# A change to a kernel

A Trainium2 kernel in raw Bass. Each change is traced through the code before it is run; then its result is given, and at the end why.

## The inputs

From the reference program:

~~~python
kernel_name = 'mk_vit_tower_postln_d2_tok_img1024_r4_194d34'
~~~

The reference program's inputs, by name, type and shape:

~~~text
x: float32 [8, 256, 64, 2]
L0_tok_log_dt: float32 [256]
L0_tok_inv_A_real: float32 [256, 64]
L0_tok_A_imag: float32 [256, 64]
L0_tok_B_ri: float32 [256, 64, 2]
L0_attn_Wqkv: float32 [256, 768]
L0_attn_Wout: float32 [256, 256]
L0_attn_head_scales: float32 [8]
L0_attn_head_dirs: float32 [8, 3]
L0_ffn_ln_g: float32 [256]
L0_ffn_ln_b: float32 [256]
L0_ffn_wq: float32 [256, 256]
L0_ffn_wk: float32 [256, 256]
L0_ffn_wv: float32 [256, 256]
L0_ffn_wo: float32 [256, 256]
L0_ffn_gate_w: float32 [8, 256]
L0_ffn_w1: float32 [8, 256, 1024]
L0_ffn_b1: float32 [8, 1024]
L0_ffn_w2: float32 [8, 1024, 256]
L0_ffn_b2: float32 [8, 256]
L1_attn_Wq: float32 [256, 128]
L1_attn_Wk: float32 [256, 128]
L1_attn_Wv: float32 [256, 256]
L1_attn_Wgk1: float32 [256, 16]
L1_attn_Wgk2: float32 [16, 128]
L1_attn_bgk2: float32 [128]
L1_attn_Wg: float32 [256, 256]
L1_attn_Wo: float32 [256, 256]
L1_attn_gw: float32 [64]
L1_ffn_W1: float32 [8, 256, 1024]
L1_ffn_b1: float32 [8, 1024]
L1_ffn_W2: float32 [8, 1024, 256]
L1_ffn_b2: float32 [8, 256]
L1_ffn_Wg: float32 [256, 8]
L1_ffn_bg: float32 [8]
~~~

## The kernel

This version passes the check below. Parts that the changes do not touch are left out, as marked.

~~~python
import numpy as np
from contextlib import ExitStack
import concourse.bass as bass
from concourse import mybir
fp32 = mybir.dt.float32
f32r = mybir.dt.float32r
bf16 = mybir.dt.bfloat16
i32 = mybir.dt.int32
u32 = mybir.dt.uint32
ALU = mybir.AluOpType
ACT = mybir.ActivationFunctionType
AX = mybir.AxisListType
P = 128
B, T, D = 8, 256, 256
# ... lines 15 to 18 left out
class Counted:
    def __init__(self, eng, sem):
        self.eng, self.sem, self.n = eng, sem, 0
    def mark(self, ins):
        self.n += 1
        ins.then_inc(self.sem, 1)
        return ins
    def step(self, ins):
        self.mark(ins)
        self.eng.wait_ge(self.sem, self.n)
    def sync(self):
        if self.n:
            self.eng.wait_ge(self.sem, self.n)
class Weights:
    def __init__(self, nc, ctx, whole, io):
        def sb(name, shape):
            return ctx.enter_context(nc.sbuf_tensor(name, shape, fp32))
        def rows_view(ap):
            return ap.rearrange("(c p) n -> p c n", p=P)
        self.loaded = whole.enter_context(nc.semaphore("weights_loaded"))
# ... lines 39 to 50 left out
        def w_in(dst, src):
            self.loads.append((dst, src))
# ... lines 53 to 57 left out
        for dst, n in ((self.wq1, "wq"), (self.wk1, "wk"), (self.wv1, "wv"), (self.wo1, "wo")):
            w_in(dst[:, :, :], rows_view(io[f"L0_ffn_{n}"]))
# ... lines 60 to 71 left out
def s4_tokens(nc, ctx, whole, x, log_dt, inv_a_real, a_imag, b_ri, h0, ident, xs, weights):
    CH, HF, NB, NA = B, T // P, 64, 4
    HP, NG = P, 4
    GT = HP // NG
    M = CH * NA
    J = P // M
    TI = GT // J
    def sb(name, shape, dt=fp32):
        return ctx.enter_context(nc.sbuf_tensor(name, shape, dt))
    xin = sb("s4_x", [P, HF, CH, N_STATE, 2])
    bin_ = sb("s4_b", [P, HF, N_STATE, 2])
    ea = sb("s4_ea", [P, 2 + HF * N_STATE])
    ex = [sb(f"s4_ex{i}", [P, 2 + HF * N_STATE]) for i in range(3)]
    exi = sb("s4_exi", [P, 2 + HF * N_STATE], i32)
    aim = sb("s4_aim", [P, HF, N_STATE])
    q = [sb(f"s4_q{i}", [P, HF, N_STATE]) for i in range(5)]
    da = sb("s4_da", [P, 2, HF, N_STATE])
    cb = sb("s4_cb", [P, 2, CH, HF, N_STATE])
    ct = [sb(f"s4_ct{i}", [P, HF, CH, N_STATE]) for i in range(2)]
    dat = sb("s4_dat", [P, 2, HP])
    cbt = sb("s4_cbt", [P, 2, CH, HP])
    pw = [sb(f"s4_pw{i}", [P, 2, GT, NB]) for i in range(2)]
    cs = [sb(f"s4_cs{i}", [P, 2, GT, CH, NA]) for i in range(2)]
# ... lines 95 to 104 stand in the diff
    loaded, x_loaded, zeroed, doubled = (sem(f"s4_{n}") for n in ("loaded", "x_loaded", "zeroed", "doubled"))
# ... lines 106 to 111 stand in the diff
    NT = 2 + 2 * CH
    xr, xi = xin[:, :, :, :, 0], xin[:, :, :, :, 1]
    shape = [P, HF, CH, N_STATE]
    br, bi = (bin_[:, :, :, i].unsqueeze(2).to_broadcast(shape) for i in range(2))
    def cb_part(i):
        return cb[:, i].rearrange("p c f n -> p f c n")
    def cmul(v, s, temps, dst, src, d, n):
        shp = [P, GT] + n
        dr, di = d[:, 0, :], d[:, 1, :]
        for _ in n:
            dr, di = dr.unsqueeze(len(dr.shape)), di.unsqueeze(len(di.shape))
        dr, di = dr.to_broadcast(shp), di.to_broadcast(shp)
        size = 1
        for k in n:
            size *= k
        u, w = ([t[:, i, :, 0:size] for i in range(2)] for t in temps)
        if len(n) > 1:
            u = [z.rearrange("p t (a c) -> p t a c", a=n[0]) for z in u]
            w = [z.rearrange("p t (a c) -> p t a c", a=n[0]) for z in w]
        s.mark(v.tensor_tensor(u[0], src[0], dr, ALU.mult))
        s.mark(v.tensor_tensor(w[0], src[1], di, ALU.mult))
        s.mark(v.tensor_tensor(u[1], src[0], di, ALU.mult))
# ... lines 134 to 139 stand in the diff
            sp.dma_start(ea[:, 0:HF], log_dt).then_inc(loaded, 16)
            sp.dma_start(ea[:, HF:].rearrange("p (f n) -> p f n", f=HF),
                         inv_a_real.rearrange("(f p) n -> p f n", p=P)).then_inc(loaded, 16)
            sp.dma_start(aim[:, :, :], a_imag.rearrange("(f p) n -> p f n", p=P)).then_inc(loaded, 16)
            sp.dma_start(bin_[:, :, :, :], b_ri.rearrange("(f p) n r -> p f n r", p=P)).then_inc(loaded, 16)
            for f in range(HF):
                sp.dma_start(xin[:, f].rearrange("p c n r -> p c (n r)"),
                             x[:, f * P:(f + 1) * P].rearrange("c p n r -> p c (n r)")).then_inc(x_loaded, 16)
            for dst, src in weights.loads:
                sp.dma_start(dst, src).then_inc(weights.loaded, 16)
            for n in range(HF * NG):
                g, f = n // HF, n % HF
                sp.wait_ge(copied, n + 1)
                for j in range(J):
                    t0 = f * P + g * GT + j * TI
                    sp.dma_start(h0[t0:t0 + TI].rearrange("t c (a b) -> (c a) t b", b=NB),
                                 out[n % 4][j * M:(j + 1) * M, :, :]).then_inc(stored[n % 4], 16)
            for k in range(4):
                sp.wait_ge(stored[k], 16 * J * NG * HF // 4)
        @block.gpsimd
        def _(pool):
            nc.gpsimd.memset(ident[:, :], 0.0).then_inc(constants, 1)
            pool.wait_ge(constants, 1)
            nc.gpsimd.affine_select(out=ident[:, :], in_=ident[:, :], compare_op=ALU.not_equal, fill=1.0,
                                    base=0, pattern=[[-1, P]], channel_multiplier=1).then_inc(constants, 1)
            g_ = nc.gpsimd
            s = Counted(pool, psteps)
            pool.wait_ge(loaded, 16 * NLOAD)
            g_.tensor_scalar(bin_[:, :, :, :], bin_[:, :, :, :], 2.0, None, ALU.mult).then_inc(doubled, 1)
            pool.wait_ge(doubled, 1)
            pool.wait_ge(x_loaded, 16 * HF)
            s.mark(g_.tensor_tensor(cb_part(0), xr, br, ALU.mult))
            s.step(g_.tensor_tensor(ct[0][:, :, :, :], xi, bi, ALU.mult))
            g_.tensor_tensor(cb_part(0), cb_part(0), ct[0][:, :, :, :], ALU.subtract).then_inc(prepared, 1)
            nc.gpsimd.memset(zero[:, :], 0.0).then_inc(constants, 1)
            pool.wait_ge(constants, 3)
# ... lines 176 to 190 stand in the diff
                     [cg[:, i, :, :, 0:2] for i in range(2)], dk[7][:, :, tok], [CH, 2])
                pool.sem_inc(strides, 1)
            pool.wait_ge(zeroed, 16)
        @block.vector
        def _(dve):
            s = Counted(dve, steps)
            v = nc.vector
            dve.wait_ge(loaded, 16 * NLOAD)
            y, r, kf = ex
# ... lines 200 to 210 left out
            for f in range(HF):
                s.mark(v.tensor_scalar(a[:, f, :], ea[:, HF + f * N_STATE:HF + (f + 1) * N_STATE],
                                       ea[:, f:f + 1], -0.5, ALU.mult, ALU.mult))
                s.mark(v.tensor_scalar(b[:, f, :], aim[:, f, :], ea[:, f:f + 1], 0.5, ALU.mult, ALU.mult))
            s.sync()
            s.mark(v.tensor_tensor(m[:, :, :], b[:, :, :], b[:, :, :], ALU.mult))
            s.step(v.tensor_scalar(dn[:, :, :], a[:, :, :], -1.0, 1.0, ALU.mult, ALU.add))
            s.mark(v.tensor_tensor(dn[:, :, :], dn[:, :, :], dn[:, :, :], ALU.mult))
            s.step(v.tensor_tensor(w[:, :, :], a[:, :, :], a[:, :, :], ALU.mult))
            s.mark(v.tensor_tensor(dn[:, :, :], dn[:, :, :], m[:, :, :], ALU.add))
            s.step(v.tensor_tensor(w[:, :, :], w[:, :, :], m[:, :, :], ALU.add))
            s.mark(v.reciprocal(dn[:, :, :], dn[:, :, :]))
            s.step(v.tensor_scalar(w[:, :, :], w[:, :, :], -1.0, 1.0, ALU.mult, ALU.add))
            s.mark(v.tensor_tensor(da[:, 0, :, :], w[:, :, :], dn[:, :, :], ALU.mult))
            s.mark(v.scalar_tensor_tensor(da[:, 1, :, :], b[:, :, :], 2.0, dn[:, :, :], ALU.mult, ALU.mult))
            dve.wait_ge(doubled, 1)
            dve.wait_ge(x_loaded, 16 * HF)
            s.mark(v.tensor_tensor(cb_part(1), xr, bi, ALU.mult))
            s.step(v.tensor_tensor(ct[1][:, :, :, :], xi, br, ALU.mult))
# ... lines 230 to 253 stand in the diff
            for k in range(5):
                act.wait_ge(transposed, k + 1)
                for i in range(4 if k < 4 else 2):
                    n = 4 * k + i
# ... lines 258 to 278 stand in the diff
            pe.wait_ge(prepared, 2)
            pe.wait_ge(constants, 2)
            for n in range(NT):
                src = cb[:, n // CH, n % CH] if n < 2 * CH else da[:, n - 2 * CH]
                last = nc.tensor.transpose(ps[n // 4][:, (n % 4) * P:(n % 4 + 1) * P],
                                           src.rearrange("p f n -> p (f n)"), ident[:, :])
                if n % 4 == 3 or n == NT - 1:
                    last.then_inc(transposed, 1)
            pe.wait_ge(columns, 5)
# ... lines 288 to 293 stand in the diff
                            t = j * TI + i
                            for f in range(HF):
# ... lines 296 to 302 stand in the diff
class Signals:
    def __init__(self, nc, ctx, prefix):
        self.nc, self.ctx, self.prefix, self.all = nc, ctx, prefix, {}
    def __call__(self, name):
        if name not in self.all:
            self.all[name] = self.ctx.enter_context(self.nc.semaphore(f"{self.prefix}_{name}"))
        return self.all[name]
    def runs(self):
        numbers = sorted(x.num for x in self.all.values())
        starts = [n for n in numbers if n - 1 not in numbers]
# ... lines 313 to 322 left out
NTB = 4
# ... lines 324 to 328 left out
ST_LAG = 5
AV_LAG = ST_LAG + 1
MT_LAG = 1
PT_RING = 6
class Unit:
    def __init__(self, kind, pair, local, index, first):
# ... lines 335 to 345 left out
        self.group = index // 8
        self.third = (2 * pair + self.bb) % 3
        self.ends_group = local % 8 == 7
        self.ends_quad = local % self.quad == self.quad - 1
        self.first = first
class Plan:
# ... lines 352 to 383 left out
    def __init__(self):
        self.units, self.slots = [], []
        self.base, self.start = {}, {}
        work = {"x": [], "a": [], "b": []}
        for item in self.X_ORDER:
# ... lines 389 to 393 left out
            self.base[kind, pair], self.start[kind, pair] = len(self.units), len(self.slots)
            for local in range(0, 16 if kind == "X0" else 64, 2):
                two = [Unit(kind, pair, local + i, len(self.units) + i, self.base[kind, pair]) for i in range(2)]
# ... lines 397 to 400 left out
        for unit in self.units:
            unit.step = quads
            quads += unit.ends_quad
# ... lines 404 to 413 left out
    def needs(self, work):
# ... lines 415 to 418 left out
        for p in range(PAIRS):
# ... lines 420 to 422 left out
            after("X0", p, 7 + AV_LAG + 2, "Y2", p, 0)
            after("X1", p, 31 + AV_LAG + 2, "Y1a", p, 0)
            after("Y2", p - 1, 0, "X0", p, 1 + AV_LAG + 2)
            after("Y1a", p - 1, 0, "X1", p, 1 + AV_LAG + 2)
            if p >= 2:
                after("X0", p - 1 - (p == 2), 7 + ST_LAG, "Y3", p, 1)
                after("X0", p - 1 - (p == 2), 7 + AV_LAG, "Y3", p, 5)
            after("Y1b", p - 3, 24, "Y2", p, 6)
            after("X1", p - 1, 15 + AV_LAG, "Y2", p, 11)
            after("X1", p - 1, 31 + ST_LAG, "Y2s", p, 0)
        after("X0", 1, 7 + AV_LAG, "Y1a", 0, 0)
# ... lines 434 to 492 left out
    def last(self, slot, lag):
        two = self.two(slot, lag)
        return two[1] if two else None
# ... lines 496 to 527 left out
def main_loop(nc, ctx, whole, io, h0, x3, ident, weights):
    plan = Plan()
    uses = BankUses(plan.tickets)
    def sb(name, shape, dt=fp32, c=ctx):
        return c.enter_context(nc.sbuf_tensor(name, shape, dt))
# ... lines 533 to 537 left out
    onesr = sb("onesr", [P, T])
# ... lines 539 to 551 left out
    q1, k1 = sb("q1", [P, 2, 8, T], f32r), sb("k1", [P, 2, 8, T], f32r)
    v1 = sb("v1", [P, 3, 2, D])
    vpad = sb("vpad", [P, 2, 2, 8, 32])
    pt = [sb(f"pt{i}", [P, 2, 2 * T]) for i in range(PT_RING // 2)]
    acc = [sb(f"acc{i}", [P, T]) for i in range(2)]
    mx = sb("mx", [P, 2, 3, 8])
    mx_hl = sb("mx_hl", [P, 2, 2, P], f32r)
    mrow = sb("mrow", [P, 2, T], f32r)
# ... lines 560 to 568 left out
    dr = sb("dr", [P, 2])
    nat = {k: sb("nat_" + k, [P, 2, TOK], f32r) for k in ("q_hi", "q_lo", "k_hi", "k_lo")}
    shared = ExitStack()
    hid = sb("hid", [P, E_IT, FT0, T], fp32, shared)
# ... lines 573 to 579 left out
    scores_ps = ctx.enter_context(nc.psum_tensor("scores_ps", [P, 2, 512], fp32))
    turned_ps = ctx.enter_context(nc.psum_tensor("turned_ps", [P, 2, 512], fp32))
    ps = [scores_ps[:, 0, :], scores_ps[:, 1, :], turned_ps[:, 0, :], turned_ps[:, 1, :]] + \
        [ctx.enter_context(nc.psum_tensor(f"ps{i}", [P, 512], fp32)) for i in range(4, 8)]
    sg = Signals(nc, ctx, "m")
# ... lines 585 to 591 left out
    def half_free(p, bb):
        return plan.base["X1", p - 1] + 32 * (bb + 1) if p else 0
# ... lines 594 to 605 left out
    block = block_ctx.enter_context(nc.Block())
    @block.sync
    def _(sp):
# ... lines 609 to 613 left out
        def load_w(p, i):
# ... lines 615 to 617 left out
            dst, sem, _ = w_slot(p, i)
            name = ("L0_ffn_w1", "L0_ffn_w2")[i % 2]
            sp.dma_start(dst.rearrange("p (c n) -> p c n", n=(F0, D)[i % 2]),
                         rows_view(io[name][E_IT * p + i // 2])).then_inc(sem, 16)
# ... lines 622 to 628 left out
        def x_stream():
            for s in range(len(plan.slots)):
                if s == plan.start["X0", 1] + 7 + AV_LAG:
                    sp.wait_ge(sg("av_done"), plan.base["X0", 1] + 16)
# ... lines 633 to 678 left out
    def _(pool):
# ... lines 680 to 691 left out
        g.affine_select(out=mask_s[:, :], in_=mask_s[:, :], compare_op=ALU.is_ge, fill=NEG,
                        base=0, pattern=[[-1, P]], channel_multiplier=1).then_inc(constants, 1)
        g.affine_select(out=mask_t[:, :], in_=mask_t[:, :], compare_op=ALU.is_ge, fill=NEG,
                        base=0, pattern=[[1, P]], channel_multiplier=-1).then_inc(constants, 1)
        g.affine_select(out=mask_g[:, :], in_=mask_g[:, :], compare_op=ALU.is_ge, fill=0.0,
                        base=0, pattern=[[1, P]], channel_multiplier=-1).then_inc(constants, 1)
# ... lines 698 to 719 left out
    def _(pe):
        mm, tr = nc.tensor.matmul, nc.tensor.transpose
        def x_slot(s):
# ... lines 723 to 733 left out
            if vs:
                if vs[0].index:
                    pe.wait_ge(sg("st_exp"), vs[0].index // 2)
                pe.wait_ge(sg("mrow"), vs[0].group + 1)
# ... lines 738 to 748 left out
            for v in vs:
                if v.causal:
                    mask_blocks(ps[2 + v.index % 2], mask_t, "st_full")
        def scores(u, qb):
            r, bank = slice(u.row, u.row + 32), ps[u.index % 2]
            if u.causal:
                c, qk = u.bb * T, qk0[u.pair]
# ... lines 756 to 759 left out
            last = mm(bank[:, qb * T:(qb + 1) * T], q1[r, u.bb, u.tile, qb * P:(qb + 1) * P],
# ... lines 761 to 763 left out
        def scores_t(v, kt):
            r, bank = slice(v.row, v.row + 32), ps[2 + v.index % 2]
            if v.causal:
                c, qk = v.bb * T, qk0[v.pair]
                mm(bank[:, 0:T] if kt == 0 else bank[:, T:3 * P], qk[r, 1, v.tile, c + kt * P:c + (kt + 1) * P],
                   qk[r, 0, v.tile, c + kt * P:c + T], start=kt == 0, stop=False, skip_group_check=True)
            else:
                mm(bank[:, kt * T:(kt + 1) * T], k1[r, v.bb, v.tile, kt * P:(kt + 1) * P], q1[r, v.bb, v.tile, :],
                   start=kt == 0, stop=False, skip_group_check=True)
        def add_maxima(v):
            r = slice(v.row, v.row + 32)
            bank, rows, which = ps[2 + v.index % 2], mrow[r, v.group % 2, :], pick[r, v.lane, :]
            if v.causal:
                mm(bank[:, 0:T], which, rows, start=False, stop=False, skip_group_check=True)
                mm(bank[:, T:3 * P], which, mrow[r, v.group % 2, P:T], start=False, stop=False, skip_group_check=True)
            else:
                mm(bank[:, :].rearrange("p (k n) -> p k n", k=2), which, rows.unsqueeze(1).to_broadcast([32, 2, T]),
                   start=False, stop=True, skip_group_check=True).then_inc(sg("st_full"), 1)
        def mask_blocks(bank, mask, signal):
            mm(bank[:, :].rearrange("p (b k) -> p b k", b=2)[:, :, 0:P], identb[:, :],
               mask[:, :].unsqueeze(1).to_broadcast([P, 2, P]), start=False, stop=True,
               skip_group_check=True).then_inc(sg(signal), 1)
        norms_asked, rows_asked = [0], [0]
        def maxima_t(group):
            pe.wait_ge(sg("mx_split"), 2 * group + 2)
            if norms_asked[0]:
                pe.wait_ge(sg("norm"), norms_asked[0])
            if rows_asked[0]:
                pe.wait_ge(sg("mrow"), rows_asked[0])
            for qb in range(2):
                last = tr(ps[5][:, T + qb * P:T + (qb + 1) * P], mx_hl[:, group % 2, qb, :].bitcast(fp32), ident[:, :])
            last.then_inc(sg("mt_full"), 1)
            rows_asked[0] = group + 1
        def values(u):
            k = u.step
            if k:
                pe.wait_ge(sg("acc"), k)
            pe.wait_ge(sg("st_exp"), u.index // 2 + 1)
            if not u.causal:
                pe.wait_ge(sg("padded"), pads[u.group])
            elif u.local == 1:
                acted(pe, "v1", u.pair)
            for kt in range(2):
                for i in range(u.quad):
                    w = plan.units[u.index - u.quad + 1 + i]
                    rows = ps[4][i * w.vw:(i + 1) * w.vw]
                    data = pt[w.index // 2 % (PT_RING // 2)][:, w.index % 2, :]
                    if w.causal:
                        last = mm(rows[:, kt * P:T], v0[w.pair][:, 2 * w.bb + kt, w.head, :],
                                  data[:, 0:T] if kt == 0 else data[:, T:3 * P], start=kt == 0, stop=kt == 1)
                    else:
                        last = mm(rows[:, 0:T], vpad[:, (pads[w.group] - 1) % 2, kt, w.n, :],
                                  data[:, kt * T:(kt + 1) * T], start=kt == 0, stop=kt == 1)
            last.then_inc(sg("av_done"), u.quad)
        def outputs_t(u):
# ... lines 819 to 821 left out
            if rows_asked[0]:
                pe.wait_ge(sg("mrow"), rows_asked[0])
            for qb in range(2):
                last = tr(ps[5][:, qb * P:(qb + 1) * P], acc[u.step % 2][:, qb * P:(qb + 1) * P], ident[:, :])
            last.then_inc(sg("o_full"), 1)
            norms_asked[0] = u.step + 1
        pads, n = {}, 0
        for unit in plan.units:
            if not unit.causal and unit.n == 0:
                n += 1
                pads[unit.group] = n
# ... lines 833 to 847 stand in the diff
            if n >= 2:
                side, act, dve = uses.freed[n - 2]
                if act:
                    pe.wait_ge(sg("y_act_" + side), act)
                if dve:
                    pe.wait_ge(sg("y_dve_" + side), dve)
            return ps[6 + n % 2]
        def evicted(name, p):
            side, act, dve = uses.done(name, p)
            if act:
# ... lines 858 to 860 left out
        def transposes(src, name, p):
            for c in range(DC):
                bank = take(f"{name}{c}", p)
                for tb in range(NTB):
                    last = tr(bank[:, tb * P:(tb + 1) * P], src[:, tb, c * P:(c + 1) * P], ident[:, :])
# ... lines 866 to 871 left out
        def tokens(name, p, w, n, side):
# ... lines 873 to 878 left out
        def project(p, name, src, w, side):
            transposes(src, name + "_t", p)
# ... lines 881 to 883 left out
            for n in range(2):
                tokens(f"{name}_{n}", p, w, n, side)
                yield
        def y3(p):
# ... lines 888 to 895 left out
            for n in range(2):
                tokens(f"v{n}", p, wt.wqkv0[:, :, 2 * D:], n, "a")
                yield
        def y2(p):
# ... lines 900 to 911 left out
            for n in range(2):
                tokens(f"w{n}", p, wt.wv1, n, "a")
# ... lines 914 to 916 left out
        def spreading(p, bb):
            for j2 in (0, 2):
                for which in "qk":
                    banks = [take(f"{which}s{bb}{j2 + i}", p) for i in range(2)]
                    for t in range(2):
                        for part in ("_hi", "_lo"):
                            for i in range(2):
                                r = slice(32 * (j2 + i), 32 * (j2 + i) + 32)
                                last = mm(banks[i][:, t * T:(t + 1) * T], spread[which + part][r, :],
                                          nat[which + part][r, t, bb * T:(bb + 1) * T], start=part == "_hi",
# ... lines 927 to 932 left out
        def y1a(p):
# ... lines 934 to 940 left out
            for e in range(E_IT):
                mv_ = [tt["b"][:, c, :].rearrange("p (b k t) -> p k b t", b=2, k=2)[:, e] for c in range(DC)]
                w1, sem, count = w_slot(p, 2 * e)
                w1 = w1.rearrange("p (c n) -> p c n", c=DC)
                pe.wait_ge(sem, count)
                for n in range(4):
                    bank = take(f"up{e}{n}", p)
                    for f in (2 * n, 2 * n + 1):
                        for c in range(DC):
                            last = mm(bank[:, (f % 2) * T:(f % 2 + 1) * T], w1[:, c, f * P:(f + 1) * P], mv_[c],
# ... lines 951 to 953 left out
                w2, sem, count = w_slot(p, 2 * e + 1)
                w2 = w2.rearrange("p (c n) -> p c n", c=FT0)
                pe.wait_ge(sem, count)
# ... lines 957 to 1038 left out
            for stage, p in plan.ORDER["b"]:
                yield from {"Y1a": y1a, "Y1b": y1b}[stage](p)
        pe.wait_ge(ready, 1)
        pe.wait_ge(constants, N_CONST)
        pe.wait_ge(sg("ones_col"), 6)
        pe.wait_ge(sg("b1_in"), 16)
        tr(ps[0][:, 0:8 * FT0], b1r[:, :], ident[0:8 * FT0, 0:8 * FT0]).then_inc(sg("b1_full"), 1)
        plan.weave(x_stream(), a_stream(), b_stream())
    @block.scalar
    def _(act):
# ... lines 1049 to 1066 stand in the diff
                    act.wait_ge(sg("st_full"), v.index + 1)
                    if v.index >= PT_RING:
                        old = plan.units[v.index - PT_RING]
                        act.wait_ge(sg("av_done"), old.index - old.local % old.quad + old.quad)
                    wide = 3 * P if v.causal else 2 * T
                    sc.activation(pt[v.index // 2 % (PT_RING // 2)][:, :, 0:wide], turned_ps[:, :, 0:wide], ACT.Exp)\
                        .then_inc(sg("st_exp"), 1)
                yield
        def full(name, p):
            filled(act, name, p)
            return ps[6 + uses.at[name, p] % 2]
        def turned(name, p, side):
            sc.copy(tt[side][:, 0, :], full(name + "_t0", p)[:, :]).then_inc(sg("y_act_" + side), 1)
# ... lines 1080 to 1082 left out
        def y3(p):
            turned("h", p, "a")
            yield
            if p >= 2:
                act.wait_ge(sg("st_full"), plan.base["X0", p - 1 - (p == 2)] + 16)
            for t in range(2):
                sc.copy(qk0[p][:, 0, t, :], full(f"q{t}", p)[:, :]).then_inc(sg("y_act_a"), 1)
                yield from pause(2)
            if p >= 2:
                act.wait_ge(sg("av_done"), plan.base["X0", p - 1 - (p == 2)] + 16)
            for n in range(2):
                sc.copy(v0[p][:, 2 * n:2 * n + 2, :, 0:32],
                        full(f"v{n}", p)[:, :].rearrange("p (b h d) -> p b h d", b=2, h=8)).then_inc(sg("y_act_a"), 1)
                yield
        def y2(p):
            turned("p0", p, "a")
            yield from pause(6)
            sc.activation(tt["a"][:, 0, :], full("xn_t0", p)[:, :], ACT.Identity, bias=wt.lnb[:, 0:1],
                          scale=wt.lng[:, 0:1]).then_inc(sg("y_act_a"), 1)
            yield
            for n in range(4):
                sc.copy(nat[("q_hi", "k_hi")[n % 2]][:, n // 2, :], full(f"n{n}", p)[:, :]).then_inc(sg("y_act_a"), 1)
                yield
            for n in range(2):
                third = (2 * p + n) % 3
                if 2 * p + n >= 3:
                    q, b = divmod(2 * p + n - 3, 2)
                    act.wait_ge(sg("av_done"), plan.base["X1", q] + 32 * (b + 1))
                sc.copy(v1[:, third, :, :], full(f"w{n}", p)[:, :].rearrange("p (b d) -> p b d", b=2))\
# ... lines 1112 to 1114 left out
        def spreading(p, bb):
            if half_free(p, bb):
                act.wait_ge(sg("st_full"), half_free(p, bb))
            for j in (0, 2):
                for which, dst in (("q", q1), ("k", k1)):
                    sc.copy(dst[:, bb, j::4, :],
# ... lines 1121 to 1125 left out
        def y1a(p):
# ... lines 1127 to 1130 left out
            for e in range(E_IT):
                for n in range(4):
                    if n % 2:
                        for m in (n - 1, n):
                            bank = full(f"up{e}{m}", p)
                            for i in range(2):
                                f = 2 * m + i
                                sc.activation(hid[:, e, f, :], bank[:, i * T:(i + 1) * T], ACT.Gelu,
                                              bias=b1c[:, (E_IT * p + e) * FT0 + f:(E_IT * p + e) * FT0 + f + 1])\
                                    .then_inc(sg("y_act_b"), 1)
                        sc.preload_act_table_set("natural_log_exp_and_others")
                    yield
                yield from pause(4)
        def y1b(p):
# ... lines 1145 to 1147 left out
            sc.copy(u1[:, :], full("u", p)[0:16, :]).then_inc(sg("y_act_b"), 1)
            yield from pause(2)
            for tb in range(NTB):
                bank = full(f"vg{tb}", p)
                sc.copy(vg[:, tb, :], bank[:, 0:D]).then_inc(sg("y_act_b"), 1)
                sc.copy(ob[:, tb, :], bank[:, D:]).then_inc(sg("y_act_b"), 1)
                if tb == 0:
                    act.wait_ge(sg("g_abs"), p + 1)
                    sc.activation(ge, ge, ACT.Exp).then_inc(sg("g_exp"), 1)
                    act.wait_ge(sg("g_exp"), p + 1)
                    sc.activation(ge, ge, ACT.Ln, bias=1.0).then_inc(sg("g_ln"), 1)
                if tb == 3:
                    act.wait_ge(sg("g_sum"), p + 1)
                    sc.activation(ge, gz, ACT.Exp).then_inc(sg("g_decay"), 1)
                    sc.activation(gm, gz, ACT.Exp, scale=-1.0).then_inc(sg("g_decay"), 1)
                    sc.activation(dr[:, :], dr[:, :], ACT.Exp).then_inc(sg("g_decay"), 1)
                yield
            acted(act, "vg3", p)
            sc.activation(yb["b"][:, :, :], ob[:, :, :], ACT.Exp, scale=-1.0).then_inc(sg("g_gate"), 1)
            yield
            act.wait_ge(sg("g_gate"), 3 * p + 1)
            sc.activation(yb["b"][:, :, :], yb["b"][:, :, :], ACT.Ln, bias=1.0).then_inc(sg("g_gate"), 1)
            yield
            act.wait_ge(sg("g_gate"), 3 * p + 2)
            sc.activation(yb["b"][:, :, :], yb["b"][:, :, :], ACT.Exp, scale=-1.0).then_inc(sg("g_gate"), 1)
            sc.copy(kT[:, :, :], full("kt", p)[:, 0:2 * P].rearrange("p (b k) -> p b k", b=2)).then_inc(sg("y_act_b"), 1)
            yield from pause(4)
            for bb in range(2):
                bank = full(f"o{bb}", p)
                sc.activation(tt["b"][:, bb, :], bank[:, :], ACT.Square).then_inc(sg("y_act_b"), 1)
                sc.copy(yb["b"][:, 2 * bb:2 * bb + 2, :], bank[:, :].rearrange("p (b d) -> p b d", b=2))\
# ... lines 1179 to 1190 left out
        sc.preload_act_table_set("natural_log_exp_and_others")
# ... lines 1192 to 1194 left out
        sc.copy(b1c[:, :], ps[0][:, 0:8 * FT0]).then_inc(sg("b1_in_place"), 1)
        plan.weave(x_stream(), a_stream(), b_stream())
    @block.vector
    def _(dve):
# ... lines 1199 to 1203 left out
        for c in range(DC):
# ... lines 1205 to 1207 left out
            s.step(v.tensor_tensor(gp[:, c], wt.dirs[:, :, :],
                                   gq[:, c, :].unsqueeze(2).to_broadcast([P, 8, 3]), ALU.mult))
# ... lines 1210 to 1212 left out
        s.mark(v.tensor_reduce(row_of[:, :], ident[:, :].rearrange("p (j r) -> p r j", j=4), AX.X, ALU.add))
        for k in spread:
            s.mark(v.memset(spread[k][:, :].bitcast(fp32), 0.0))
        s.sync()
        s.mark(v.tensor_tensor(head_rows[:, :], row_of[:, 0:4:2], row_of[:, 1:4:2], ALU.add))
        for k, parts in PARTS.items():
            for part in parts:
                s.mark(v.tensor_copy(spread[k][:, :].rearrange("p (h q d) -> p h q d", h=4, q=4)[:, :, part, :],
                                     row_of[:, :].rearrange("p (h d) -> p h d", h=4)))
        s.sync()
        for i in range(2):
            s.mark(v.tensor_scalar(pick[:, i, :], onesr[:, 0:P], head_rows[:, i:i + 1], None, ALU.mult))
        s.sync()
        dve.sem_inc(ready, 1)
        def x_stream():
            s = Counted(dve, sg("x_steps"))
            def maxima(us):
                u, blocks = us[0], 3 if us[0].causal else 2
                dve.wait_ge(sg("s_full"), u.index + 2)
                v.tensor_reduce(mx[:, u.group % 2, 0:blocks, u.n:u.n + 2].rearrange("p b n -> p n b"),
                                scores_ps[:, :, 0:blocks * (P if u.causal else T)]
                                .rearrange("p n (b k) -> p n b k", b=blocks),
                                AX.X, ALU.max, negate=True).then_inc(sg("s_max"), 1)
            def split(u):
                i = u.group % 2
# ... lines 1238 to 1240 left out
                if u.group >= 2:
                    dve.wait_ge(sg("mt_full"), u.group - 1)
                for b in range(2):
                    rows = mx_hl[:, i, b, :].rearrange("p (g r) -> p r g", g=4)
                    raw = mx[:, i, b, :].rearrange("p (e g) -> p e g", e=2)
                    s.mark(v.tensor_copy(rows[:, 0:4:2], raw))
                s.sync()
                for b in range(2):
                    rows = mx_hl[:, i, b, :].rearrange("p (g r) -> p r g", g=4)
                    raw = mx[:, i, b, :].rearrange("p (e g) -> p e g", e=2)
                    v.tensor_tensor(rows[:, 1:5:2], raw, rows[:, 0:4:2].bitcast(fp32), ALU.subtract)\
                        .then_inc(sg("mx_split"), 1)
            def normalise(u):
# ... lines 1254 to 1260 left out
                v.tensor_tensor(heads_out[u.kind][:, 2 * u.bb:2 * u.bb + 2, h * u.dim:(h + q) * u.dim]
                                .rearrange("p b (h d) -> p b h d", h=q), o[:, :, :, 0:u.dim],
                                rc[:, 0:2 * q].rearrange("p (b h) -> p b h", b=2).unsqueeze(3)
                                .to_broadcast([P, 2, q, u.dim]), ALU.mult).then_inc(sg("norm"), 1)
            for t in range(len(plan.slots)):
                us = plan.two(t, 0)
                if us:
                    maxima(us)
                    if us[1].ends_group:
                        split(us[1])
                u = plan.last(t, AV_LAG + 2)
                if u and u.ends_quad:
# ... lines 1273 to 1283 left out
        def normalised(side, dst, root):
            for tb in range(NTB):
                s.mark(v.tensor_scalar(dst[:, tb, :], yb[side][:, tb, :], mv[side][:, tb, 0:1], root[:, tb:tb + 1],
                                       ALU.subtract, ALU.mult))
            s.sync()
        def moments(side):
            s.sync()
            for tb in range(NTB):
                s.mark(v.bn_aggr(mv[side][:, tb, :], stats[side][:, tb, :]))
# ... lines 1293 to 1296 left out
        def statistics(side, blocks):
            for tb in blocks:
                s.mark(v.bn_stats(stats[side][:, tb, :], yb[side][:, tb, :]))
# ... lines 1300 to 1306 left out
        def signal(name):
            s.sync()
            dve.sem_inc(sg(name), 1)
        def y3(p):
            turned("h", p, "a")
            yield
            if p >= 2:
                dve.wait_ge(sg("st_full"), plan.base["X0", p - 1 - (p == 2)] + 16)
# ... lines 1315 to 1319 left out
        def y2(p):
# ... lines 1321 to 1344 left out
            for n in range(4):
                w, bank = "qk"[n % 2], full(f"n{n}", p)
                acted(dve, f"n{n}", p)
                v.tensor_tensor(nat[w + "_lo"][:, n // 2, :], bank[:, :], nat[w + "_hi"][:, n // 2, :].bitcast(fp32),
                                ALU.subtract).then_inc(sg("y_dve_a"), 1)
# ... lines 1350 to 1352 left out
        def spreading(p, bb):
            if half_free(p, bb):
                dve.wait_ge(sg("st_full"), half_free(p, bb))
            for j in (1, 3):
                for which, dst in (("q", q1), ("k", k1)):
                    v.tensor_copy(dst[:, bb, j::4, :],
# ... lines 1359 to 1363 left out
        def y1a(p):
# ... lines 1365 to 1367 left out
            for n in range(2):
                add_projection("p1", p, n, h, False, "b")
                if n:
                    dve.sem_inc(sg("xf"), 1)
# ... lines 1372 to 1375 left out
            for e in range(E_IT):
                for n in range(4):
                    if n == 0:
                        for bb in range(2):
                            s.mark(v.tensor_tensor(h[:, 2 * bb + e, :], h[:, 2 * bb + e, :], b2b[:, e, :], ALU.add))
                        s.sync()
                        if e:
                            dve.sem_inc(sg("b2_used"), 1)
# ... lines 1384 to 1391 left out
        def y1b(p):
# ... lines 1393 to 1404 left out
            s.mark(v.tensor_scalar(gm, gz, 0.0, None, ALU.min))
# ... lines 1406 to 1410 left out
            s.step(v.tensor_tensor(gm, gm, ge, ALU.subtract))
            s.step(v.tensor_scalar(gm, gm, 1 / 16.0, None, ALU.mult))
            for bb in range(2):
                s.mark(v.tensor_tensor_scan(gG[:, bb * T:(bb + 1) * T], onesr[:, :], gm[:, bb * T:(bb + 1) * T],
# ... lines 1415 to 1418 left out
            for tb in range(NTB):
                s.mark(v.tensor_scalar(gz[:, tb * P:(tb + 1) * P], gG[:, tb * P:(tb + 1) * P], mid[tb], None,
                                       ALU.subtract))
            for bb in range(2):
                s.mark(v.tensor_tensor(dr[:, bb:bb + 1], mid[2 * bb + 1], mid[2 * bb], ALU.subtract))
# ... lines 1424 to 1435 left out
            for h2 in range(NHG // 2):
                for h_ in (2 * h2, 2 * h2 + 1):
                    v.tensor_tensor(g4[:, h_, :].rearrange("p (b t) -> p b t", b=NTB),
                                    full(f"at{h_}", p)[:, :].rearrange("p (b t) -> p b t", b=NTB),
                                    mask_g[:, :].unsqueeze(1).to_broadcast([P, NTB, P]), ALU.mult)\
# ... lines 1441 to 1443 left out
            for bb in range(2):
                for h_ in range(NHG):
                    r = slice(h_ * DK, (h_ + 1) * DK)
                    v.tensor_scalar(sd[r, bb, h_ * DV:(h_ + 1) * DV], bank[r, bb * D + h_ * DV:bb * D + (h_ + 1) * DV],
                                    dr[r, bb:bb + 1], None, ALU.mult).then_inc(sg("y_dve_b"), 1)
            yield
            s.step(v.tensor_tensor(ob[:, :, :].rearrange("p t (h d) -> p (t h) d", d=DV),
                                   ob[:, :, :].rearrange("p t (h d) -> p (t h) d", d=DV),
                                   wt.gwb[:, :].unsqueeze(1).to_broadcast([P, NTB * NHG, DV]), ALU.mult))
# ... lines 1453 to 1461 left out
            s.step(v.tensor_tensor(yb["b"][:, :, :].rearrange("p t (h d) -> p (t h) d", d=DV),
                                   yb["b"][:, :, :].rearrange("p t (h d) -> p (t h) d", d=DV),
                                   rs["b"][1][:, :].unsqueeze(2).to_broadcast([P, NTB * NHG, DV]), ALU.mult))
# ... lines 1465 to 1486 left out
def expert_mixture(nc, ctx, io, x3, xs, ys, out, ident):
    NTB = B * T // P
    E, F = 8, 1024
    FT = F // P
    GRP, NG = 4, NTB // 4
# ... lines 1492 to 1496 left out
    def sb(name, shape, dt=fp32):
        return ctx.enter_context(nc.sbuf_tensor(name, shape, dt))
    sg = Signals(nc, ctx, "x")
# ... lines 1500 to 1511 left out
    before, ones = sb("x_before", [P, P]), sb("x_ones", [P, P])
    lo, pr, eq, oh1, oh2, both, sa, sc_ = (sb(f"x_{n}", [P, NTB, E])
                                          for n in ("lo", "pr", "eq", "oh1", "oh2", "both", "sa", "sc"))
# ... lines 1515 to 1522 left out
    ps = [ctx.enter_context(nc.psum_tensor(f"x_ps{i}", [P, 512], fp32)) for i in range(8)]
    with nc.Block() as block:
        @block.sync
        def _(sp):
            for g in range(NG):
# ... lines 1528 to 1548 left out
            for g in range(NG):
# ... lines 1550 to 1552 left out
            sp.wait_ge(sg("stored"), 16 * NG)
        @block.gpsimd
        def _(pool):
            g = nc.gpsimd
            g.iota(rank[:, :], pattern=[[1, E]], base=-E, channel_multiplier=0,
                   allow_small_or_imprecise_dtypes=True).then_inc(sg("constants"), 1)
            g.iota(tile_no[:, :, :], pattern=[[1, TILES], [0, E]], base=0, channel_multiplier=0,
# ... lines 1560 to 1562 left out
            g.affine_select(out=before[:, :], in_=ones[:, :], compare_op=ALU.is_ge, fill=0.0, base=-1,
                            pattern=[[1, P]], channel_multiplier=-1).then_inc(sg("constants"), 1)
            pool.wait_ge(sg("slots"), 1)
            for g_ in range(NG):
                pool.wait_ge(sg(f"x_in{g_}"), 16)
# ... lines 1568 to 1581 left out
        def _(pe):
# ... lines 1583 to 1605 left out
            for g in range(NG):
                if g + 1 < NG:
# ... lines 1608 to 1656 left out
        def _(act):
            sc = nc.scalar
            for g in range(NG):
# ... lines 1660 to 1662 left out
                sc.copy(xTr[:, g % 2, 0, :], ps[g % 2 * 2][:, :]).then_inc(sg("xT0"), 1)
            act.wait_ge(sg("b1_full"), 1)
            sc.copy(b1c[:, :], ps[6][:, 0:E * FT]).then_inc(sg("b1"), 1)
            act.wait_ge(sg("shifted"), 1)
            sc.activation(pr[:, :, :], lo[:, :, :], ACT.Exp).then_inc(sg("exps"), 1)
            act.wait_ge(sg("two"), 1)
            sc.activation(dd[:, :], m2[:, :], ACT.Exp).then_inc(sg("exps"), 1)
            def rows_in(i):
# ... lines 1671 to 1673 left out
                sc.copy(xtT[:, i % 2, :, :], ps[6 + i % 2][:, 0:D].rearrange("p (c t) -> p c t", c=DC))\
# ... lines 1675 to 1690 left out
        def _(dve):
# ... lines 1692 to 1703 left out
            dve.wait_ge(sg("scores_full"), NG)
# ... lines 1705 to 1707 left out
            v.tensor_tensor(lo[:, :, :], lo[:, :, :], over(m1[:, :]), ALU.subtract).then_inc(sg("shifted"), 1)
# ... lines 1709 to 1723 left out
            v.tensor_tensor(both[:, :, :], oh1[:, :, :], oh2[:, :, :], ALU.add).then_inc(sg("both"), 1)
            v.tensor_tensor(m2[:, :], m2[:, :], m1[:, :], ALU.subtract).then_inc(sg("two"), 1)
# ... lines 1726 to 1733 left out
            src, dst = sa, sc_
            for d in (1, 2, 4, 8):
                s.mark(v.tensor_copy(dst[:, 0:d, :], src[:, 0:d, :]))
                s.step(v.tensor_tensor(dst[:, d:, :], src[:, d:, :], src[:, 0:NTB - d, :], ALU.add))
                src, dst = dst, src
# ... lines 1739 to 1778 left out
            for tb in range(1, NTB, 2):
# ... lines 1780 to 1787 left out
                dve.sem_inc(sg("combined"), 2)
                for t in two:
                    s.mark(v.bn_stats(stats[:, t, :], acc[:, t, :]))
                if tb % GRP == GRP - 1:
# ... lines 1792 to 1799 left out
                    for k in range(g.start, g.stop):
                        v.tensor_scalar(acc[:, k, :], acc[:, k, :], mv[:, k, 0:1], rs[1][:, k % GRP:k % GRP + 1],
                                        ALU.subtract, ALU.mult).then_inc(sg("normed"), 1)
# ... lines 1803 to 1838 left out
~~~

## The check

Each version is built for the chip and then run in the instruction-level simulator with its race detector on. The run must end, and the outputs must be finite and agree with the reference within bounds. A version can fail by a data race, a semaphore race, a deadlock, NaN or inf, wrong values, a read of memory that it has not written, or a refusal by the build. The simulator fills memory that was never written with NaN and refuses most reads of bytes that still belong to an earlier tile. The race detector takes semaphore waits and drains, with what follows from them, as order. Queue order serves between TensorE's matmuls and transposes, except in the row-tile case below; on another engine it does not order a compute instruction's write after an earlier compute instruction's read, whatever the distance. It also counts as data races, when nothing orders them, two engines on one PSUM bank and 32-partition quadrant, reads included; two matmuls from different row tiles of one tiling mode into one bank and quadrant; and two Pool instructions in which different Q7 cores both read or both write the same 16 partitions, the cores being counted from each operand's start partition. A wait on an engine's compute instruction covers its earlier compute instructions. Most reads of SBUF or PSUM bytes last written under another tensor's name are refused, padding included.

## Change 1, to the kernel above

~~~diff
--- before.py
+++ after.py
@@ -95,10 +95,16 @@
     csn = [sb(f"s4_csn{i}", [P, GT, CH, NA]) for i in range(2)]
     dk = [sb(f"s4_dk{i}", [P, 2, HP]) for i in range(8)]
     dk2 = sb("s4_sq", [P, HP])
-    t1, t2 = sb("s4_t1", [P, 2, GT, NB // 2]), sb("s4_t2", [P, 2, GT, NB // 2])
+    t1 = sb("s4_t1", [P, 2, GT * NB // 2])
+    N8 = 8
+    p8 = sb("s4_p8", [P, 2, HP, N8])
     pt1, pt2 = sb("s4_pt1", [P, 2, GT, 2 * CH]), sb("s4_pt2", [P, 2, GT, 2 * CH])
     out = [sb(f"s4_out{i}", [P, TI, NB]) for i in range(4)]
-    ps = [ctx.enter_context(nc.psum_tensor(f"s4_ps{i}", [P, 512], fp32)) for i in range(8)]
+    ps = [ctx.enter_context(nc.psum_tensor(f"s4_ps{i}", [P, 512], fp32)) for i in range(5)]
+    second = ctx.enter_context(nc.psum_tensor("s4_second", [P, 1024], fp32))
+    ps_out = ps[3:5]
+    def factor(k):
+        return ps[k // 2][:, k % 2 * 2 * HP:(k % 2 + 1) * 2 * HP].rearrange("p (i t) -> p i t", i=2)
     def sem(n):
         return whole.enter_context(nc.semaphore(n))
     zero = sb("s4_zero", [P, D])
@@ -106,6 +112,8 @@
     prepared, transposed, columns = sem("s4_prepared"), sem("s4_transposed"), sem("s4_columns")
     squares, powers, strides, negated = (sem(f"s4_{n}") for n in ("squares", "powers", "strides", "negated"))
     banks_full, copied = sem("s4_banks_full"), sem("s4_copied")
+    factors, eighths, heads_in = sem("s4_factors"), sem("s4_eighths"), sem("s4_heads_in")
+    firsts = sem("s4_firsts")
     stored = [sem(f"s4_stored{i}") for i in range(4)]
     steps, psteps, constants = sem("s4_steps"), sem("s4_psteps"), sem("s4_constants")
     NLOAD = 4
@@ -134,6 +142,17 @@
         s.step(v.tensor_tensor(w[1], src[1], dr, ALU.mult))
         s.mark(v.tensor_tensor(dst[0], u[0], w[0], ALU.subtract))
         s.step(v.tensor_tensor(dst[1], u[1], w[1], ALU.add))
+    def powers_of(v, s, dst, src, d, tokens, n):
+        shp = [P, tokens, n]
+        dr, di = (d[:, i, :].unsqueeze(2).to_broadcast(shp) for i in range(2))
+        u = [t1[:, i, 0:tokens * n].rearrange("p (t n) -> p t n", n=n) for i in range(2)]
+        w = second[:, 0:tokens * n].rearrange("p (t n) -> p t n", n=n)
+        s.mark(v.tensor_tensor(u[0], src[0], dr, ALU.mult))
+        s.mark(v.tensor_tensor(u[1], src[0], di, ALU.mult))
+        s.step(v.tensor_tensor(w, src[1], di, ALU.mult))
+        s.step(v.tensor_tensor(dst[0], u[0], w, ALU.subtract))
+        s.step(v.tensor_tensor(w, src[1], dr, ALU.mult))
+        s.step(v.tensor_tensor(dst[1], u[1], w, ALU.add))
     with nc.Block() as block:
         @block.sync
         def _(sp):
@@ -176,15 +195,13 @@
             rows = xs.shape[0] // P
             pool.dma_start(xs.rearrange("(p r) d -> p r d", p=P),
                            zero[:, :].unsqueeze(1).to_broadcast([P, rows, D])).then_inc(zeroed, 16)
-            pool.wait_ge(columns, 5)
-            pool.wait_ge(squares, 1)
+            pool.wait_ge(squares, 8)
             for g in range(NG):
                 cg, tok = cs[g % 2], slice(g * GT, (g + 1) * GT)
                 if g >= 2:
                     pool.wait_ge(banks_full, g - 1)
                     pool.wait_ge(negated, g - 1)
-                for i in range(2):
-                    s.step(g_.tensor_copy(cg[:, i, :, :, 0], cbt[:, i, :, tok].rearrange("p c t -> p t c")))
+                pool.wait_ge(firsts, 2 * (g + 1))
                 cmul(g_, s, (pt1, pt2), [cg[:, i, :, :, 1] for i in range(2)], [cg[:, i, :, :, 0] for i in range(2)],
                      dk[6][:, :, tok], [CH])
                 cmul(g_, s, (pt1, pt2), [cg[:, i, :, :, 2:4] for i in range(2)],
@@ -230,24 +247,34 @@
             s.step(v.tensor_tensor(cb_part(1), cb_part(1), ct[1][:, :, :, :], ALU.add))
             dve.sem_inc(prepared, 1)
             dve.wait_ge(columns, 5)
+            s.mark(v.memset(p8[:, 0, :, 0:1], 1.0))
+            s.mark(v.memset(p8[:, 1, :, 0:1], 0.0))
             s.step(v.tensor_copy(dk[0][:, :, :], dat[:, :, :]))
+            dve.sem_inc(squares, 1)
             for k in range(7):
                 cur, nxt = dk[k], dk[k + 1]
                 s.mark(v.tensor_tensor(dk2[:, :], cur[:, 1, :], cur[:, 1, :], ALU.mult))
                 s.step(v.tensor_tensor(nxt[:, 0, :], cur[:, 0, :], cur[:, 0, :], ALU.mult))
                 s.mark(v.tensor_tensor(nxt[:, 0, :], nxt[:, 0, :], dk2[:, :], ALU.subtract))
                 s.step(v.scalar_tensor_tensor(nxt[:, 1, :], cur[:, 0, :], 2.0, cur[:, 1, :], ALU.mult, ALU.mult))
-            dve.sem_inc(squares, 1)
+                dve.sem_inc(squares, 1)
+            for k in range(3):
+                n = 1 << k
+                dve.wait_ge(factors, 2 * (k // 2) + 2)
+                powers_of(v, s, [p8[:, i, :, n:2 * n] for i in range(2)], [p8[:, i, :, 0:n] for i in range(2)], factor(k),
+                          HP, n)
+            dve.sem_inc(eighths, 1)
+            dve.wait_ge(factors, 6)
             for g in range(NG):
-                pg = pw[g % 2]
+                pg, tok = pw[g % 2], slice(g * GT, (g + 1) * GT)
                 if g >= 2:
                     dve.wait_ge(banks_full, g - 1)
-                s.mark(v.memset(pg[:, 0, :, 0:1], 1.0))
-                s.step(v.memset(pg[:, 1, :, 0:1], 0.0))
-                for k in range(6):
+                for k in range(3, 6):
                     n = 1 << k
-                    cmul(v, s, (t1, t2), [pg[:, i, :, n:2 * n] for i in range(2)],
-                         [pg[:, i, :, 0:n] for i in range(2)], dk[k][:, :, g * GT:(g + 1) * GT], [n])
+                    if k == 4:
+                        dve.wait_ge(heads_in, g + 1)
+                    base = [p8[:, i, tok, :] if k == 3 else pg[:, i, :, 0:n] for i in range(2)]
+                    powers_of(v, s, [pg[:, i, :, n:2 * n] for i in range(2)], base, factor(k)[:, :, tok], GT, n)
                 dve.sem_inc(powers, 1)
         @block.scalar
         def _(act):
@@ -258,21 +285,43 @@
                     dst = cbt[:, n // CH, n % CH, :] if n < 2 * CH else dat[:, n - 2 * CH, :]
                     last = nc.scalar.copy(dst, ps[k][:, i * P:(i + 1) * P])
                 last.then_inc(columns, 1)
+            for k in range(6):
+                act.wait_ge(squares, k + 1)
+                nc.scalar.copy(factor(k), dk[k][:, :, :]).then_inc(factors, 1)
+            def first_columns(g):
+                if g >= 2:
+                    act.wait_ge(banks_full, g - 1)
+                for i in range(2):
+                    nc.scalar.copy(cs[g % 2][:, i, :, :, 0],
+                                   cbt[:, i, :, g * GT:(g + 1) * GT].rearrange("p c t -> p t c")).then_inc(firsts, 1)
+            def first_powers(g):
+                if g >= 2:
+                    act.wait_ge(banks_full, g - 1)
+                nc.scalar.copy(pw[g % 2][:, :, :, 0:N8], p8[:, :, g * GT:(g + 1) * GT, :]).then_inc(heads_in, 1)
             def negate(g):
                 act.wait_ge(strides, g + 1)
                 if g >= 2:
                     act.wait_ge(banks_full, g - 1)
                 nc.scalar.mul(csn[g % 2][:, :, :, :], cs[g % 2][:, 1], -1.0).then_inc(negated, 1)
+            act.wait_ge(columns, 5)
+            for g in range(2):
+                first_columns(g)
+            act.wait_ge(eighths, 1)
+            for g in range(2):
+                first_powers(g)
             negate(0)
             for g in range(NG):
                 if g + 1 < NG:
                     negate(g + 1)
                 act.wait_ge(banks_full, g + 1)
+                if g + 2 < NG:
+                    first_columns(g + 2)
+                    first_powers(g + 2)
                 for f in range(HF):
                     n = HF * g + f
                     if n >= 4:
                         act.wait_ge(stored[n % 4], 16 * J * (n // 4))
-                    nc.scalar.copy(out[n % 4][:, :, :], ps[n][:, :].rearrange("p (t b) -> p t b", b=NB))\
+                    nc.scalar.copy(out[n % 4][:, :, :], ps_out[f][:, :].rearrange("p (t b) -> p t b", b=NB))\
                         .then_inc(copied, 1)
         @block.tensor
         def _(pe):
@@ -288,6 +337,8 @@
             for g in range(NG):
                 pe.wait_ge(powers, g + 1)
                 pe.wait_ge(negated, g + 1)
+                if g:
+                    pe.wait_ge(copied, HF * g)
                 for i in range(TI):
                     for part in range(2):
                         for j in range(J):
@@ -296,7 +347,7 @@
                                 rows = slice(64 * f, 64 * f + 64)
                                 lhs = csn[g % 2][rows, t] if part else cs[g % 2][rows, 0, t]
                                 last = nc.tensor.matmul(
-                                    ps[HF * g + f][j * M:(j + 1) * M, i * NB:(i + 1) * NB],
+                                    ps_out[f][j * M:(j + 1) * M, i * NB:(i + 1) * NB],
                                     lhs.rearrange("p c a -> p (c a)"), pw[g % 2][rows, part, t, :],
                                     start=part == 0, stop=part == 1)
                 last.then_inc(banks_full, 1)
@@ -833,15 +884,15 @@
         def x_stream():
             for s in range(len(plan.slots)):
                 x_slot(s)
-                u = plan.last(s, AV_LAG)
-                if u and u.ends_quad:
-                    values(u)
                 u = plan.last(s, MT_LAG)
                 if u and u.ends_group:
                     maxima_t(u.group)
                 u = plan.last(s, AV_LAG + 2)
                 if u and u.ends_quad:
                     outputs_t(u)
+                u = plan.last(s, AV_LAG)
+                if u and u.ends_quad:
+                    values(u)
                 yield
         def take(name, p):
             n = uses.at[name, p]
@@ -1049,18 +1100,18 @@
         sc = nc.scalar
         def x_stream():
             for s in range(len(plan.slots)):
+                u = plan.last(s, MT_LAG)
+                if u and u.ends_group:
+                    act.wait_ge(sg("mt_full"), u.group + 1)
+                    if u.group >= 2:
+                        act.wait_ge(sg("st_full"), 8 * (u.group - 1))
+                    sc.copy(mrow[:, u.group % 2, :], ps[5][:, T:]).then_inc(sg("mrow"), 1)
                 u = plan.last(s, AV_LAG + 1)
                 if u and u.ends_quad:
                     act.wait_ge(sg("av_done"), u.index + 1)
                     if u.step >= 2:
                         act.wait_ge(sg("o_full"), u.step - 1)
                     sc.copy(acc[u.step % 2][:, :], ps[4][:, 0:T]).then_inc(sg("acc"), 1)
-                u = plan.last(s, MT_LAG)
-                if u and u.ends_group:
-                    act.wait_ge(sg("mt_full"), u.group + 1)
-                    if u.group >= 2:
-                        act.wait_ge(sg("st_full"), 8 * (u.group - 1))
-                    sc.copy(mrow[:, u.group % 2, :], ps[5][:, T:]).then_inc(sg("mrow"), 1)
                 vs = plan.two(s, ST_LAG)
                 if vs:
                     v = vs[1]
~~~

### Trace

**Step 1. Hunks in order.**
- Allocations: `t1` becomes `[P, 2, GT * NB // 2]`, `t2` goes, `p8` `[P,2,128,8]` arrives. PSUM becomes five `ps` banks plus `second` (1024 fp32), with `ps_out` and `factor(k)`.
- Semaphores: `factors`, `eighths`, `heads_in`, `firsts`.
- `powers_of`: a complex multiply on VectorE using `t1` and `second`.
- Pool: waits `squares` 8 and `firsts`, and loses `columns` and the column-0 copies.
- VectorE: `squares` is raised 8 times; `p8` is built once; each group does only k = 3..5.
- ScalarE: copies factors to PSUM, plus `first_columns` and `first_powers`; evicts from `ps_out[f]`.
- TensorE: waits `copied`, writes `ps_out[f]`.
- Main loop, TensorE: `values` moves after `maxima_t` and `outputs_t`.
- Main loop, ScalarE: the `mrow` copy moves ahead of the `acc` copy.

**Step 2. Space.** HP = 128, NG = 4, GT = 32, J = 4, TI = 8. The old `t1` and `t2` were 8 KiB per partition each. The new `t1` is 2·1024·4 = 8 KiB and `p8` is 2·128·8·4 = 8 KiB, so SBUF is level. PSUM is 5 + 2 = 7 banks where 8 stood. The transposes use `ps[n // 4]` with n up to 17, index 4 at most, so five suffice. `factor(k)` spans 256 columns: k = 0,1 in bank 0, 2,3 in bank 1, 4,5 in bank 2. Four more semaphores are added; the whole count is not visible.

**Step 3. Are the operands of `powers_of` legal?** `src[0]*dr` has SBUF and PSUM inputs. `src[1]*di` into `w` has one PSUM input and an fp32 PSUM output. `u[0] - w` has `t1` in SBUF and `w` in PSUM. No instruction takes two PSUM tensors, which the Trainium skill's PSUM page says would make the second read as zeros. `w` holds tokens·n elements: 128, 256, 512 in the head loop; 256, 512, 1024 per group. The last fills `second` and both halves of `t1` exactly. `second` is two whole banks used by VectorE alone; a write across both has only VectorE there. The one-bank limit in the skill is for a matmul output.

**Step 4. Ordering inside `powers_of`.** Two marks, then `s.step` on `w`, wait for all three. `dst[0]` reads `w` and steps before `w` is rewritten; `dst[1]` steps last, so the next call's `t1` writes come after its reads. The algebra is s0·dr − s1·di and s0·di + s1·dr. With `p8[...,0]` = 1 + 0i, k = 0 makes power 1, k = 1 makes 2..3, k = 2 makes 4..7. Per group, k = 3 makes 8..15 from `p8`, k = 4 makes 16..31, k = 5 makes 32..63. The two memsets are marked and covered by the following `s.step` on `dk[0]`.

**Step 5. Do the factor banks collide?** ScalarE copies `factor(k)` after `squares` k+1. VectorE raises 1 after `dk[0]`, then one per pass of seven, each behind a step: 8 in all, matching Pool's `squares, 8`. VectorE reads `factor(0)` after `factors` ≥ 2·0+2 = 2, so both halves of bank 0 are written. k = 1 again waits 2; k = 2 waits 4, which covers bank 1 entire. Then 6 covers bank 2. ScalarE may write bank 1 while VectorE reads bank 0: different banks. The old transpose data in banks 0..2 was read by ScalarE before `columns` 5, which VectorE awaited before the first `squares`. The whole-bank wait, `2 * (k // 2) + 2`, closes this.

**Step 6. Column 0.** ScalarE waits `columns` 5 on its own copies before reading `cbt`. `first_columns(0)` and `(1)` bring `firsts` to 4. Pool at g = 0 waits 2, g = 1 waits 4, g = 2 waits 6, g = 3 waits 8. `cs[0]` is rewritten for g = 2 only after `banks_full` ≥ 1; that matmul group had waited `negated` 1, which follows `strides` 1, so Pool's reads and ScalarE's negate are behind it too. TensorE reads column 0 after `negated`, itself after `strides` and `firsts`. Writer and readers are ordered.

**Step 7. First eight powers.** `first_powers` reads `p8` after `eighths` 1. VectorE's k = 3 touches `pg` 8..15 and reads `p8`, so it needs no head. k = 4 waits `heads_in` g+1 before reading `pg[0:16]`. Rewriting `pw[0]` for g = 2 waits `banks_full` 1, after `powers` 1, hence after VectorE's reads. TensorE's `powers` wait carries the heads with it.

**Step 8. Does the s4 chain deadlock?** ScalarE: factors, columns 0 and 1, `eighths`, powers 0 and 1, `negate(0)`, then g = 0: `negate(1)` needs `strides` 2, and Pool has `firsts` 4. `banks_full` 1 needs `powers` 1 and `negated` 1, both available. Then columns 2 and powers 2, copies 1 and 2. g = 1: `negate(2)` needs Pool g = 2: `banks_full` 1, `negated` 1, `firsts` 6, all past. TensorE g = 1 waits `copied` 2, already issued. g = 2: `negate(3)` needs `firsts` 8, given in g = 1. g = 3: TensorE waits `copied` 6, from trip 2. It drains.

**Step 9. Output banks.** f = 0 uses rows 0..63 into `ps[3]`, f = 1 rows 64..127 into `ps[4]`, so different row tiles stay in different banks. Reuse waits `copied` 2g. Each column block i finishes part 1 before block i+1 starts, and within a block each j writes its own 32-partition quadrant, so `start`, which clears the bank's bits only on the quadrants it writes, harms no open sum. ScalarE's copy of n ≥ 4 into `out[n % 4]` keeps its `stored` wait.

**Step 10. Main-loop swap: a cycle?** At slot s, `maxima_t` needs `mx_split` and `norm` from VectorE slot s−1 and earlier `mrow`. `outputs_t` for s−8 waits this slot's `mrow`, which ScalarE now does first, needing only `mt_full` and older `st_full`. ScalarE's `acc` for s−7 needs `av_done` from TensorE slot s−1 and `o_full` of two quads back (slot s−1 at the latest if a quad takes one slot). `values` for s−6 then waits `acc` of ScalarE slot s and `st_exp` of ScalarE slot s−1. The exp of slot s needs `st_full` from `x_slot(s)` and `av_done` of a quad ending by s−7, issued in slot s−1. Nothing on ScalarE in slot s needs `values(s)`. Lines 819–821 of `outputs_t` are left out and untouched.

**Step 11. Main-loop banks.** In `ps[5]` the order is still maxima, `mrow` read, outputs, normalise: `maxima_t` waits `norm`, `outputs_t` waits `rows_asked`. `rows_asked` and `norms_asked` are traced in the same relative order, so the counts hold. In `ps[4]`, `values` waits `acc` ≥ k and the copy waits `av_done`. `acc[step % 2]` keeps its `o_full` wait. Users that might have relied on `o_full` to cover `values` of the same slot would be in unseen lines; the printed ones use `av_done`.

**Step 12. Weighing.** No fault follows from the printed lines. The riskiest access is VectorE reading `factor(k)` in banks ScalarE is still filling, closed by `dve.wait_ge(factors, 2 * (k // 2) + 2)` and the wait for 6. Remaining doubt lies in left-out main-loop lines and the semaphore total. The forecast is that the version passes.

Verdict before the run: it passes the check (chance of passing: 87 in 100).

### Result

The version passed the check. It also gave the right result on a Trainium2 chip.

## Why change 1 passed

A near version failed with a data race:

~~~text
PsumBankConflict: PSUM bank conflict (core 0): DVE READ(s4_ps0) and the earlier Activation WRITE(s4_ps0) both use PSUM bank 0, partitions 0-31, and nothing orders them: the earlier instruction is Activation instruction #20 and engine DVE is only synchronized with Activation instructions through #19.
Prior Instruction I-525 : ACT TensorCopy wait:S[s4_squares]>=2 out=[dt.float32@s4_ps0_set+256:[[512, 128], [1, 256]]] in=[dt.float32@s4_dk1_set:[[256, 128], [1, 256]]]  update:S[s4_factors]++1
[cut]
~~~

From that version to this one:

~~~diff
--- before.py
+++ after.py
@@ -261,5 +261,5 @@
             for k in range(3):
                 n = 1 << k
-                dve.wait_ge(factors, k + 1)
+                dve.wait_ge(factors, 2 * (k // 2) + 2)
                 powers_of(v, s, [p8[:, i, :, n:2 * n] for i in range(2)], [p8[:, i, :, 0:n] for i in range(2)], factor(k),
                           HP, n)
~~~

The easiest place to break is the sharing of PSUM banks between ScalarE and VectorE. `factor(k)` puts two factors of 256 columns in one bank, so k = 0 and k = 1 share bank 0, 2 and 3 bank 1, 4 and 5 bank 2. ScalarE fills them one at a time with `nc.scalar.copy(factor(k), dk[k][:, :, :]).then_inc(factors, 1)`, while VectorE reads `factor(0)` in `powers_of`.

The near version waited `dve.wait_ge(factors, k + 1)`, which is 1 for k = 0. Its message shows the consequence: the ACT copy of `s4_dk1_set` into `s4_ps0_set+256`, which raises `s4_factors`, is not ordered with a DVE read of `s4_ps0`. The columns are disjoint but the bank is the same.

The line `dve.wait_ge(factors, 2 * (k // 2) + 2)` gives 2, 2, 4, so a bank is complete before VectorE reads it, and `dve.wait_ge(factors, 6)` covers the last bank before the group loop. While VectorE reads bank 0, ScalarE can write only banks 1 and 2.

The deciding rule is in the message, and the Trainium skill's PSUM page says the same of the chip: two engines on one bank and 32-partition quadrant collide, disjoint columns included.

The trace in hindsight. The forecast was right. Step 5 decided it: waits of 2, 2, 4 and then 6, recounted, each cover both halves of the bank read, and step 12 names this access as the riskiest. Steps 10 and 11 rested partly on left-out lines, such as those opening `outputs_t`, and step 10 also on "if a quad takes one slot". The pass settles for the simulator the doubts about the semaphore total, the main-loop swap and those unseen lines; the chip run gave the right result.

When values are moved into PSUM so that one engine fills them piece by piece while another reads, count the wait by whole banks, not by pieces: the reader must wait for every write into the bank and 32-partition quadrant it touches that does not itself wait for the read.
